# A change to a kernel

A Trainium2 kernel in raw Bass. Each change is traced through the code before it is run; then its result is given, and at the end why.

## The inputs

From the reference program:

~~~python
kernel_name = 'mk_conv_preact_d1_conv_nchw256_r2_d849b3'
_drawn_inputs = setup_inputs
def setup_inputs(seed: int=0):
    np.random.seed(seed)
    _w = jnp.asarray
    def _rec_inputs():
        import jax
        import jax.numpy as jnp
        _gk = jax.random.key(seed)
        x = -0.0002091 + 1 * jax.random.normal(jax.random.fold_in(_gk, 1), (32, 128, 56, 56), jnp.float32)
        return x
    x = _rec_inputs()
    def _L0_conv_setup():
        import jax, jax.numpy as jnp
        import numpy as np
        THRESHOLD = 0.05
        def _quantize(weight, Wp, Wn):
            max_val = jnp.max(jnp.abs(weight))
            safe_max = jnp.where(max_val > 0, max_val, jnp.ones_like(max_val))
            w_norm = jnp.where(max_val > 0, weight / safe_max, weight)
            delta = THRESHOLD * jnp.max(jnp.abs(w_norm))
            tern = jnp.where(w_norm > delta, 1.0, jnp.where(w_norm < -delta, -1.0, 0.0)).astype(weight.dtype)
            wq = jnp.where(tern > 0, Wp[0] * tern, jnp.where(tern < 0, Wn[0] * tern, tern))
            return wq
        key = jax.random.key(seed)
        k1, k2, k3 = jax.random.split(key, 3)
        x = jax.random.normal(k1, (32, 128, 56, 56), dtype=jnp.float32)
        weight = jax.random.normal(k2, (128, 128, 3, 3), dtype=jnp.float32) * 0.05
        bias = jax.random.normal(k3, (128,), dtype=jnp.float32) * 0.01
        Wp = jnp.ones((1,), dtype=jnp.float32)
        Wn = jnp.ones((1,), dtype=jnp.float32)
        return {'x': x, 'weight': weight, 'bias': bias, 'Wp': Wp, 'Wn': Wn}
    _L0_conv_all = _L0_conv_setup()
    _L0_conv_in = {k: v for k, v in _L0_conv_all.items() if k in ('weight', 'bias', 'Wp', 'Wn')}
    del _L0_conv_all
    return {'x': x, 'L0_conv_weight': _L0_conv_in['weight'], 'L0_conv_bias': _L0_conv_in['bias'], 'L0_conv_Wp': _L0_conv_in['Wp'], 'L0_conv_Wn': _L0_conv_in['Wn']}
def setup_inputs(seed=0):
    import zlib
    import numpy as np
    out = dict(_drawn_inputs(seed))
    spreads = {}
    factors = {'L0_conv_bias': 174.019}
    for name, (base, spread) in spreads.items():
        noise = np.random.default_rng([zlib.crc32(name.encode()), seed]).standard_normal(out[name].shape)
        drawn = base * np.exp(spread * noise) if base else spread * noise
        out[name] = jnp.asarray(drawn.astype(out[name].dtype))
    for name, factor in factors.items():
        out[name] = (out[name] * factor).astype(out[name].dtype)
    return out
~~~

## The kernel

This version passes the check below.

~~~python
from contextlib import ExitStack
import concourse.bass as bass
from concourse import mybir
P = 128
GROUPS = 32
EPS = 1e-5
THRESHOLD = 0.05
NORM_SCALE = 256.0
VAR_SCALE = (NORM_SCALE / 2) ** -2
X_BUFS = 4
HALVES = 2
C, D, A, B = range(4)
EVEN, ODD = range(2)
BANKS = 4
VAR_COL, MEAN_COL = 510, 511
HI, LO = range(2)
PSUM_BANK = 512
WARM_UP = 7
TURNS = (0.5, -0.5, -1.0)
ALU = mybir.AluOpType
ACT = mybir.ActivationFunctionType
F16 = mybir.dt.float16
F32 = mybir.dt.float32
I32 = mybir.dt.int32
AX_X = mybir.AxisListType.X
def conv_preact_kernel(nc, x, weight, bias, wp, wn, out):
    N_IMG, CH, H, W = x.shape
    TAPS = 3
    PAIRS = W // 2
    ROWS = H // HALVES
    COLS = ROWS * PAIRS
    BANK_ROWS = H // BANKS
    BANK_COLS = BANK_ROWS * PAIRS
    FIRST_ROWS = ROWS + 1
    GROUP_N = CH // GROUPS * H * W
    assert CH == P and weight.shape == (P, P, TAPS, TAPS) and H % HALVES == 0 and W % 2 == 0
    assert N_IMG % X_BUFS == 0 and N_IMG >= 2 * X_BUFS
    assert H % BANKS == 0 and BANKS % HALVES == 0 and BANK_COLS <= VAR_COL and TAPS * P <= PSUM_BANK
    x_dram = x.rearrange("n c h w -> n c (h w)")
    out_dram = out.rearrange("n c h w -> n c (h w)")
    with ExitStack() as ctx:
        def sb(name, shape, dt=F32):
            return ctx.enter_context(nc.sbuf_tensor(name, shape, dt))
        def sem(name):
            return ctx.enter_context(nc.semaphore(name))
        x_sb = [sb(f"x{b}", [P, H, W]) for b in range(X_BUFS)]
        plane = [sb(f"plane{j}", [P, H, PAIRS]) for j in range(4)]
        other_c = sb("other_c", [P, H, PAIRS])
        parts = sb("parts", [P, 2, 4, 2, H, PAIRS], F16)
        c_sb = sb("c_sb", [P, BANKS, BANK_ROWS, PAIRS])
        d_sb = sb("d_sb", [P, BANKS, BANK_ROWS, PAIRS])
        y_sb = [sb(f"y{b}", [P, H, W]) for b in range(X_BUFS)]
        junk = sb("junk", [P, H * W], F16)
        w_raw = y_sb[1][:].rearrange("p h w -> p (h w)")[:, 0:P * TAPS * TAPS]
        w_pos = sb("w_pos", [P, P, TAPS, TAPS], F16)
        w_neg = sb("w_neg", [P, P, TAPS, TAPS], F16)
        w_lhsT = sb("w_lhsT", [P, 4, TAPS, P], F16)
        turn = sb("turn", [P, len(TURNS), P], F16)
        ident = sb("ident", [P, P])
        group_mean = sb("group_mean", [P, P])
        w_absmax = sb("w_absmax", [P, 1])
        w_max = sb("w_max", [P, 1])
        above = sb("above", [P, 1])
        below = sb("below", [P, 1])
        bias_sb = sb("bias_sb", [P, 1])
        wp_sb = sb("wp_sb", [P, 1])
        wn_sb = sb("wn_sb", [P, 1])
        equal = sb("equal", [P, 1])
        differ = sb("differ", [1, 1], I32)
        no_bias = sb("no_bias", [P, 1])
        eps_sb = sb("eps_sb", [P, 1])
        neg_eps_sb = sb("neg_eps_sb", [P, 1])
        root_of_zero = sb("root_of_zero", [P, 1])
        out_scale = sb("out_scale", [P, 2, 2])
        sums = sb("sums", [P, X_BUFS, 2])
        first_sum = sb("first_sum", [P, 1])
        negmean = sb("negmean", [P, X_BUFS])
        neg2mean = sb("neg2mean", [P, X_BUFS])
        neg_var = sb("neg_var", [P, X_BUFS])
        std = sb("std", [P, X_BUFS])
        rstd0 = sb("rstd0", [P, X_BUFS])
        newton = sb("newton", [P, X_BUFS])
        norm_scale = sb("norm_scale", [P, X_BUFS])
        even_ps = ctx.enter_context(nc.psum_tensor("even_rows", [P, BANKS * PSUM_BANK], F32))
        odd_ps = ctx.enter_context(nc.psum_tensor("odd_rows", [P, BANKS * PSUM_BANK], F32))
        STATS_BANK = (BANKS - 1) * PSUM_BANK
        var_ps = even_ps[:, STATS_BANK + VAR_COL:STATS_BANK + VAR_COL + 1]
        mean_ps = even_ps[:, STATS_BANK + MEAN_COL:STATS_BANK + MEAN_COL + 1]
        stats_ps = even_ps[:, STATS_BANK + VAR_COL:STATS_BANK + MEAN_COL + 1]
        def product_ps(odd, b0=0, b1=BANKS):
            banks = (odd_ps if odd else even_ps)[:].rearrange("p (b c) -> p b c", c=PSUM_BANK)
            return banks[:, b0:b1, 0:BANK_COLS].rearrange("p b (r w) -> p b r w", w=PAIRS)
        x_loaded = [sem(f"x_loaded{b}") for b in range(X_BUFS)]
        last_output_loaded = sem("last_output_loaded")
        residual_added = [[sem(f"residual_added{b}_{h}") for h in range(HALVES)] for b in range(X_BUFS)]
        y_stored = [[sem(f"y_stored{b}_{h}") for h in range(HALVES)] for b in range(X_BUFS)]
        w_loaded = sem("w_loaded")
        scalars_loaded = sem("scalars_loaded")
        bias_loaded = sem("bias_loaded")
        consts_step = sem("consts_step")
        consts_ready = sem("consts_ready")
        w_max_local = sem("w_max_local")
        w_max_turned = sem("w_max_turned")
        half_x_loaded = sem("half_x_loaded")
        half_hi_ready = sem("half_hi_ready")
        half_lo_ready = sem("half_lo_ready")
        w_step = sem("w_step")
        flag_ready = sem("flag_ready")
        scale_ready = sem("scale_ready")
        zero_ready = sem("zero_ready")
        w_ternary = sem("w_ternary")
        w_turned = sem("w_turned")
        w_ready = sem("w_ready")
        last_w_ready = sem("last_w_ready")
        sum_ready = sem("sum_ready")
        mean_summed = sem("mean_summed")
        negmean_ready = sem("negmean_ready")
        sumsq_ready = sem("sumsq_ready")
        var_summed = sem("var_summed")
        var_ready = sem("var_ready")
        std_ready = sem("std_ready")
        rstd_ready = sem("rstd_ready")
        newton_ready = sem("newton_ready")
        scale_of_x_ready = sem("scale_of_x_ready")
        edges_ready = sem("edges_ready")
        plane_ready = [sem(f"plane_ready{j}") for j in range(4)]
        hi_ready = [sem(f"hi_ready{j}") for j in range(4)]
        lo_ready = [sem(f"lo_ready{j}") for j in range(4)]
        product_done = [sem(f"product_done{j}") for j in range(4)]
        c_ready = sem("c_ready")
        d_ready = sem("d_ready")
        even_done = sem("even_done")
        last_residual = sem("last_residual")
        half_residual_added = sem("half_residual_added")
        last_bank_done = [sem(f"last_bank_done{j}") for j in (EVEN, ODD)]
        first_rows_done = [sem(f"first_rows_done{j}") for j in (EVEN, ODD)]
        last_rows_done = [sem(f"last_rows_done{j}") for j in (EVEN, ODD)]
        last_rows_stored = sem("last_rows_stored")
        odd_done = sem("odd_done")
        def wait(eng, s, value):
            if not (isinstance(value, int) and value <= 0):
                eng.wait_ge(s, value)
        class Image:
            def __init__(self, q, j):
                self.buf = j % X_BUFS
                self.turn = q + j // X_BUFS
                self.pair = j % 2
                self.q, self.j = q, j
            def count(self, per=1, plus=0):
                return self.q * (per * X_BUFS) + (self.j * per + plus)
            def half(self, h, per=1, plus=0):
                return self.count(HALVES * per, h * per + plus)
        def slots(p, eng, emit, ahead=3):
            q0 = p * N_IMG // X_BUFS
            for k in range(-1, N_IMG + 1):
                emit(*[Image(q0, k + d) if 0 <= k + d < N_IMG else None for d in range(-1, ahead)])
        w_max_ps = odd_ps[:, PSUM_BANK:PSUM_BANK + P]
        def turned_ps(j):
            ps, bank = {C: (even_ps, 0), D: (even_ps, 1), A: (odd_ps, 2), B: (odd_ps, 3)}[j]
            return ps[:, bank * PSUM_BANK:bank * PSUM_BANK + TAPS * P]
        def plane_of(img, j):
            return other_c if j == C and img.pair else plane[j]
        def sum_of(img):
            k = (img.buf - 1) % X_BUFS
            return sums[:, k, 1:2]
        def b_slice(img):
            return slice(img.buf, img.buf + 1)
        def part(img, j, which):
            return parts[:, img.pair, j, which]
        def first_rows(t, h):
            return t[:, h * FIRST_ROWS:FIRST_ROWS + h * (H - FIRST_ROWS), :]
        def columns(t, odd):
            return t[:].rearrange("p h (w o) -> p h w o", o=2)[:, :, :, odd]
        def columns_of(t, b0, b1, odd):
            return t[:].rearrange("p (b r) (w o) -> p b r w o", b=BANKS, o=2)[:, b0:b1, :, :, odd]
        block = ctx.enter_context(nc.Block())
        @block.sync
        def _(sp):
            def run(p):
                def half_of(t, h):
                    return t[:, ROWS * h:ROWS * (h + 1), :].rearrange("p h w -> p (h w)")
                def in_dram(t, img, h):
                    return t[img.count(plus=-p * N_IMG)][:, h * 2 * COLS:(h + 1) * 2 * COLS]
                def residuals(img, h):
                    by_vector = img.buf == X_BUFS - 1 or h == 1 and img.buf == X_BUFS - 2
                    return (img.turn + 1) * 16 - 16 * p * by_vector
                def load(img, h, first=False):
                    loaded = half_x_loaded if first and h == 0 else x_loaded[img.buf]
                    sp.dma_start(half_of(x_sb[img.buf], h), in_dram(x_dram, img, h)).then_inc(loaded, 16)
                def x_free(img):
                    for of in plane_ready + [edges_ready, sumsq_ready]:
                        sp.wait_ge(of, img.count(plus=1 - X_BUFS))
                def store(img, h, by_vector=False):
                    if by_vector:
                        sp.wait_ge(half_residual_added, 1)
                    else:
                        sp.wait_ge(residual_added[img.buf][h], residuals(img, h))
                    sp.dma_start(in_dram(out_dram, img, h), half_of(y_sb[img.buf], h)).then_inc(y_stored[img.buf][h], 16)
                def store_last(img):
                    for of in first_rows_done:
                        sp.wait_ge(of, p + 1)
                    sp.dma_start(in_dram(out_dram, img, 0), half_of(y_sb[img.buf], 0)).then_inc(y_stored[img.buf][0], 16)
                    y = y_sb[img.buf][:].rearrange("p h w -> p (h w)")
                    to = out_dram[img.count(plus=-p * N_IMG)]
                    cut = 2 * COLS + 2 * BANK_COLS
                    for of in last_rows_done:
                        sp.wait_ge(of, p + 1)
                    sp.dma_start(to[:, 2 * COLS:cut], y[:, 2 * COLS:cut]).then_inc(y_stored[img.buf][1], 16)
                    sp.wait_ge(even_done, img.count(plus=1))
                    sp.wait_ge(odd_done, img.count(plus=1))
                    sp.dma_start(to[:, cut:], y[:, cut:]).then_inc(last_rows_stored, 16)
                def load_last_output(img):
                    for of in plane_ready + [edges_ready, sumsq_ready]:
                        sp.wait_ge(of, img.count(plus=1))
                    for h in range(HALVES):
                        sp.dma_start(half_of(x_sb[img.buf], h), in_dram(out_dram, img, h)).then_inc(last_output_loaded, 16)
                def emit(prev, now, nxt, far, third, fourth):
                    if nxt and not now:
                        for img in (nxt, far, third, fourth):
                            if img.buf != nxt.buf or img is nxt:
                                if p == 0 and img is far:
                                    sp.wait_ge(w_loaded, 16)
                                load(img, 0, first=img is nxt)
                                load(img, 1, first=img is nxt)
                    if now and fourth:
                        x_free(fourth)
                        load(fourth, 0)
                        load(fourth, 1)
                    if prev and now:
                        store(prev, 0)
                        store(prev, 1, by_vector=p == 0 and not nxt)
                    elif prev:
                        store_last(prev)
                    if p and now and nxt and not far:
                        load_last_output(nxt)
                slots(p, sp, emit, ahead=5)
            def all_stored(p):
                for b in range(X_BUFS):
                    for h in range(HALVES):
                        sp.wait_ge(y_stored[b][h], (p + 1) * N_IMG // X_BUFS * 16)
                sp.wait_ge(last_rows_stored, 16 * (p + 1))
            run(0)
            sp.wait_ge(flag_ready, 1)
            second_pass = sp.value_load(differ[0:1, 0:1], min_val=0, max_val=1)
            all_stored(0)
            with sp.If(second_pass != 0):
                run(1)
                all_stored(1)
        @block.gpsimd
        def _(pool):
            nc.gpsimd.memset(group_mean[:], -1.0 / GROUP_N).then_inc(consts_step, 1)
            nc.gpsimd.memset(ident[:], 0.0).then_inc(consts_step, 1)
            nc.gpsimd.memset(turn[:], 0.0).then_inc(consts_step, 1)
            pool.wait_ge(consts_step, 3)
            per = P // GROUPS
            g = group_mean[:].rearrange("p (g c) -> p g c", c=per)
            nc.gpsimd.affine_select(out=g, in_=g, compare_op=ALU.is_ge, fill=0.0, base=0,
                                    pattern=[[-per, GROUPS], [0, per]], channel_multiplier=1).then_inc(consts_step, 1)
            nc.gpsimd.affine_select(out=ident[:], in_=ident[:], compare_op=ALU.not_equal, fill=1.0, base=0,
                                    pattern=[[-1, P]], channel_multiplier=1).then_inc(consts_ready, 1)
            pool.wait_ge(consts_step, 4)
            nc.gpsimd.affine_select(out=g, in_=g, compare_op=ALU.is_ge, fill=0.0, base=per - 1,
                                    pattern=[[per, GROUPS], [0, per]], channel_multiplier=-1).then_inc(consts_ready, 1)
            for i, by in enumerate(TURNS):
                nc.gpsimd.affine_select(out=turn[:, i], in_=turn[:, i], compare_op=ALU.not_equal, fill=by, base=0,
                                        pattern=[[-1, P]], channel_multiplier=1).then_inc(consts_ready, 1)
            def run(p):
                def difference_b(img, h):
                    rows = slice(h * ROWS, (h + 1) * ROWS)
                    even = columns(x_sb[img.buf], EVEN)
                    ins = nc.gpsimd.tensor_tensor(plane[B][:, rows, 0:PAIRS - 1], even[:, rows, 0:PAIRS - 1],
                                                  even[:, rows, 1:], ALU.subtract)
                    if h:
                        ins.then_inc(plane_ready[B], 1)
                def first_half_b(img, now):
                    pool.wait_ge(x_loaded[img.buf], img.turn * 32 + 32)
                    wait(pool, lo_ready[B], img.count())
                    if now:
                        wait(pool, product_done[A], now.half(1, 1, 1))
                        pool.wait_ge(plane_ready[A], img.count(plus=1))
                    else:
                        pool.wait_ge(sum_ready, img.count(plus=1))
                    difference_b(img, 0)
                def second_half_b(img, prev):
                    if prev:
                        wait(pool, product_done[B], prev.half(1, 1, 1))
                    pool.wait_ge(lo_ready[D], img.count(plus=1))
                    difference_b(img, 1)
                def add_residual(img, h):
                    written = img.count(plus=1)
                    pool.wait_ge(consts_ready, 2 + len(TURNS))
                    pool.wait_ge(even_done, written)
                    pool.wait_ge(odd_done, written)
                    y = y_sb[img.buf][:, ROWS * h:ROWS * (h + 1), :].rearrange("p h w -> p (h w)")
                    of = (out_dram if p else x_dram)[img.count(plus=-p * N_IMG)][:, h * 2 * COLS:(h + 1) * 2 * COLS]
                    pool.dma_start(y, of, accum_op=ALU.add).then_inc(residual_added[img.buf][h], 16)
                def emit(prev, now, nxt, far):
                    if now:
                        second_half_b(now, prev)
                    if prev and now:
                        add_residual(prev, 0)
                        if nxt or p:
                            add_residual(prev, 1)
                    if nxt:
                        first_half_b(nxt, now)
                slots(p, pool, emit)
            run(0)
            pool.wait_ge(flag_ready, 1)
            with pool.If(pool.value_load(differ[0:1, 0:1], min_val=0, max_val=1) != 0):
                run(1)
        @block.scalar
        def _(act):
            act.dma_start(w_raw, weight.rearrange("o i h w -> o (i h w)")).then_inc(w_loaded, 16)
            act.dma_start(wp_sb[:], wp.rearrange("(a b) -> a b", a=1).broadcast_to([P, 1])).then_inc(scalars_loaded, 16)
            act.dma_start(wn_sb[:], wn.rearrange("(a b) -> a b", a=1).broadcast_to([P, 1])).then_inc(scalars_loaded, 16)
            act.dma_start(bias_sb[:], bias.rearrange("(c a) -> c a", a=1)).then_inc(bias_loaded, 16)
            act.wait_ge(zero_ready, 3)
            nc.scalar.activation(root_of_zero[:], no_bias[:], ACT.Sqrt)
            def run(p):
                def copy_turned_weights(js):
                    for j in js:
                        wait(act, product_done[j], p * N_IMG * HALVES)
                        act.wait_ge(w_turned, 4 * p + j + 1)
                        nc.scalar.activation(w_lhsT[:, j].rearrange("p k c -> p (k c)"), turned_ps(j),
                                             ACT.Copy).then_inc(last_w_ready, 1)
                def copy_c(img):
                    if p == 0:
                        act.wait_ge(scale_ready, 1)
                        act.wait_ge(bias_loaded, 16)
                    act.wait_ge(product_done[C], img.half(HALVES - 1, 1, 1))
                    wait(act, odd_done, img.count())
                    nc.scalar.activation(c_sb[:], product_ps(EVEN), ACT.Identity, bias=(no_bias if p else bias_sb)[:, 0:1],
                                         scale=out_scale[:, p, 0:1]).then_inc(c_ready, 1)
                def copy_d(img):
                    act.wait_ge(product_done[D], img.half(HALVES - 1, 1, 1))
                    wait(act, even_done, img.count())
                    nc.scalar.activation(d_sb[:], product_ps(ODD), ACT.Identity, bias=(no_bias if p else bias_sb)[:, 0:1],
                                         scale=out_scale[:, p, 1:2]).then_inc(d_ready, 1)
                def make_hi(img, j):
                    act.wait_ge(scale_of_x_ready, img.count(plus=1))
                    act.wait_ge(plane_ready[j], img.count(plus=1))
                    if j in (A, B):
                        act.wait_ge(edges_ready, img.count(plus=1))
                    wait(act, product_done[j], img.count(HALVES, -HALVES))
                    nc.scalar.activation(part(img, j, HI), plane_of(img, j)[:], ACT.Copy,
                                         scale=norm_scale[:, b_slice(img)]).then_inc(hi_ready[j], 1)
                def centre(img):
                    act.wait_ge(sum_ready, img.count(plus=1))
                    act.wait_ge(negmean_ready, img.count(plus=1))
                    c = plane_of(img, C)
                    nc.scalar.activation(c[:], c[:], ACT.Identity,
                                         bias=neg2mean[:, b_slice(img)]).then_inc(plane_ready[C], 1)
                def make_first_hi(img):
                    act.wait_ge(scale_of_x_ready, img.count(plus=1))
                    act.wait_ge(plane_ready[C], img.count(plus=1))
                    wait(act, product_done[C], img.count(HALVES, -HALVES))
                    for h, ready in ((0, half_hi_ready), (1, hi_ready[C])):
                        nc.scalar.activation(first_rows(part(img, C, HI), h), first_rows(plane_of(img, C), h), ACT.Copy,
                                             scale=norm_scale[:, b_slice(img)]).then_inc(ready, 1)
                def take_mean(img, first=False):
                    if first:
                        act.wait_ge(mean_summed, 2 * p + img.j + 1)
                    else:
                        act.wait_ge(var_summed, img.count())
                    b = b_slice(img)
                    nc.scalar.activation(neg2mean[:, b], mean_ps, ACT.Copy, scale=2.0)
                    nc.scalar.activation(negmean[:, b], mean_ps, ACT.Copy).then_inc(negmean_ready, 1)
                def edges(img):
                    act.wait_ge(negmean_ready, img.count(plus=1))
                    for j in (A, B):
                        wait(act, lo_ready[j], img.count())
                    xs, bias = x_sb[img.buf], negmean[:, b_slice(img)]
                    nc.scalar.activation(plane[A][:, :, 0], xs[:, :, 1], ACT.Identity, bias=bias)
                    nc.scalar.activation(plane[B][:, :, PAIRS - 1], xs[:, :, W - 2], ACT.Identity,
                                         bias=bias).then_inc(edges_ready, 1)
                def sum_squares(img):
                    act.wait_ge(negmean_ready, img.count(plus=1))
                    nc.scalar.activation(junk[:], x_sb[img.buf][:].rearrange("p h w -> p (h w)"), ACT.Square,
                                         bias=negmean[:, b_slice(img)],
                                         accum_out=sums[:, img.buf, 0:1]).then_inc(sumsq_ready, 1)
                def root(img):
                    act.wait_ge(var_summed, img.count(plus=1))
                    b = b_slice(img)
                    nc.scalar.activation(neg_var[:, b], var_ps, ACT.Identity, bias=neg_eps_sb[:],
                                         scale=VAR_SCALE).then_inc(var_ready, 1)
                    nc.scalar.activation(std[:, b], var_ps, ACT.Sqrt, bias=eps_sb[:],
                                         scale=-VAR_SCALE).then_inc(std_ready, 1)
                def emit(prev, now, nxt, far):
                    first_slot, second_slot = not now and not prev, now and not prev
                    if first_slot:
                        take_mean(nxt, first=True)
                        sum_squares(nxt)
                        edges(nxt)
                        root(nxt)
                        centre(nxt)
                        make_first_hi(nxt)
                        take_mean(far, first=True)
                        make_hi(nxt, D)
                    elif now:
                        if second_slot:
                            copy_turned_weights((A, B))
                            make_hi(now, A)
                        if nxt:
                            sum_squares(nxt)
                        make_hi(now, B)
                        copy_c(now)
                        if nxt:
                            root(nxt)
                        if far:
                            take_mean(far)
                        copy_d(now)
                        if nxt:
                            centre(nxt)
                            make_hi(nxt, C)
                            make_hi(nxt, D)
                            edges(nxt)
                            make_hi(nxt, A)
                slots(p, act, emit)
            run(0)
            act.wait_ge(flag_ready, 1)
            with act.If(act.value_load(differ[0:1, 0:1], min_val=0, max_val=1) != 0):
                for h in range(HALVES):
                    act.wait_ge(y_stored[1][h], N_IMG // X_BUFS * 16)
                act.dma_start(w_raw, weight.rearrange("o i h w -> o (i h w)")).then_inc(w_loaded, 16)
                run(1)
        @block.vector
        def _(dve):
            nc.vector.memset(eps_sb[:], EPS * VAR_SCALE).then_inc(zero_ready, 1)
            nc.vector.memset(neg_eps_sb[:], -EPS * VAR_SCALE).then_inc(zero_ready, 1)
            nc.vector.memset(no_bias[:], 0.0).then_inc(zero_ready, 1)
            steps = [0]
            def step(ins):
                steps[0] += 1
                ins.then_inc(w_step, 1)
                dve.wait_ge(w_step, steps[0])
            pos = w_pos[:].rearrange("p c h w -> p (c h w)")
            neg = w_neg[:].rearrange("p c h w -> p (c h w)")
            def local_max():
                dve.wait_ge(w_loaded, 16)
                nc.vector.tensor_reduce(w_absmax[:], w_raw, AX_X, ALU.max,
                                        apply_absolute_value=True).then_inc(w_max_local, 1)
            def ternary_weights():
                dve.wait_ge(scalars_loaded, 32)
                nc.vector.tensor_tensor(equal[:], wp_sb[:], wn_sb[:], ALU.is_equal).then_inc(w_step, 1)
                steps[0] += 1
                dve.wait_ge(w_max_turned, 1)
                step(nc.vector.tensor_reduce(w_max[:], w_max_ps, AX_X, ALU.max))
                nc.vector.tensor_scalar(above[:], w_max[:], THRESHOLD, None, ALU.mult)
                step(nc.vector.tensor_scalar(below[:], w_max[:], -THRESHOLD, None, ALU.mult))
                step(nc.vector.tensor_scalar(neg, w_raw, below[:], equal[:], ALU.is_lt, ALU.mult))
                nc.vector.scalar_tensor_tensor(pos, w_raw, above[:], neg, ALU.is_gt, ALU.subtract).then_inc(w_ternary, 1)
            def negative_weights():
                dve.wait_ge(w_loaded, 32)
                dve.wait_ge(w_ternary, 1)
                nc.vector.tensor_scalar(neg, w_raw, below[:], None, ALU.is_lt).then_inc(w_ternary, 1)
            def output_scales():
                nc.vector.tensor_tensor(differ[:], wp_sb[0:1, :], wn_sb[0:1, :], ALU.not_equal).then_inc(flag_ready, 1)
                nc.vector.tensor_scalar(out_scale[:, 0, 0:1], wp_sb[:], 1.0 / NORM_SCALE, None, ALU.mult)
                nc.vector.tensor_scalar(out_scale[:, 0, 1:2], wp_sb[:], -1.0 / NORM_SCALE, None, ALU.mult)
                nc.vector.tensor_scalar(out_scale[:, 1, 0:1], wn_sb[:], -1.0 / NORM_SCALE, None, ALU.mult)
                nc.vector.tensor_scalar(out_scale[:, 1, 1:2], wn_sb[:], 1.0 / NORM_SCALE, None, ALU.mult).then_inc(scale_ready, 1)
            def run(p):
                def turned_weights(js):
                    for j in js:
                        wait(dve, product_done[j], p * N_IMG * HALVES)
                        dve.wait_ge(w_turned, 4 * p + j + 1)
                        nc.vector.tensor_copy(w_lhsT[:, j].rearrange("p k c -> p (k c)"), turned_ps(j)).then_inc(w_ready, 1)
                def plane_free(img, j):
                    dve.wait_ge(x_loaded[img.buf], img.turn * 32 + 32)
                    wait(dve, lo_ready[j], img.count())
                def make_c(img):
                    dve.wait_ge(x_loaded[img.buf], img.turn * 32 + 32)
                    wait(dve, lo_ready[C], img.count(plus=-1))
                    xs = x_sb[img.buf]
                    nc.vector.scalar_tensor_tensor(plane_of(img, C)[:], columns(xs, EVEN), 1.0, columns(xs, ODD), ALU.mult, ALU.add,
                                                   accum_out=sum_of(img)).then_inc(sum_ready, 1)
                def make_first_c(img, h):
                    if h == 0:
                        dve.wait_ge(half_x_loaded, 16 * (p + 1))
                        wait(dve, lo_ready[C], img.count(plus=-1))
                    else:
                        dve.wait_ge(x_loaded[img.buf], img.turn * 32 + 32)
                    xs, rows = x_sb[img.buf], slice(h * ROWS, (h + 1) * ROWS)
                    ins = nc.vector.scalar_tensor_tensor(plane_of(img, C)[:, rows], columns(xs, EVEN)[:, rows], 1.0, columns(xs, ODD)[:, rows],
                                                         ALU.mult, ALU.add,
                                                         accum_out=sum_of(img) if h else first_sum[:])
                    if h == 0:
                        ins.then_inc(x_loaded[img.buf], 16)
                    else:
                        ins.then_inc(sum_ready, 1)
                def make_first_d(img, h):
                    plane_free(img, D)
                    rows = slice(h * ROWS, (h + 1) * ROWS)
                    ins = nc.vector.tensor_tensor(plane[D][:, rows], columns(x_sb[img.buf], ODD)[:, rows],
                                                  columns(x_sb[img.buf], EVEN)[:, rows], ALU.subtract)
                    if h:
                        ins.then_inc(plane_ready[D], 1)
                def make_d(img):
                    plane_free(img, D)
                    xs = x_sb[img.buf]
                    nc.vector.tensor_tensor(plane[D][:], columns(xs, ODD), columns(xs, EVEN),
                                            ALU.subtract).then_inc(plane_ready[D], 1)
                def make_a(img):
                    plane_free(img, A)
                    odd = columns(x_sb[img.buf], ODD)
                    nc.vector.tensor_tensor(plane[A][:, :, 1:], odd[:, :, 1:], odd[:, :, 0:PAIRS - 1],
                                            ALU.subtract).then_inc(plane_ready[A], 1)
                def first_rstd(img):
                    b = b_slice(img)
                    dve.wait_ge(std_ready, img.count(plus=1))
                    nc.vector.reciprocal(rstd0[:, b], std[:, b]).then_inc(rstd_ready, 1)
                def newton_factor(img):
                    b = b_slice(img)
                    dve.wait_ge(rstd_ready, img.count(plus=1))
                    dve.wait_ge(var_ready, img.count(plus=1))
                    nc.vector.scalar_tensor_tensor(newton[:, b], neg_var[:, b], rstd0[:, b], rstd0[:, b],
                                                   ALU.mult, ALU.mult).then_inc(newton_ready, 1)
                def scale_of_x(img):
                    b = b_slice(img)
                    dve.wait_ge(newton_ready, img.count(plus=1))
                    nc.vector.scalar_tensor_tensor(norm_scale[:, b], newton[:, b], 3.0, rstd0[:, b],
                                                   ALU.add, ALU.mult).then_inc(scale_of_x_ready, 1)
                def rstd_of_x(img):
                    first_rstd(img)
                    newton_factor(img)
                    scale_of_x(img)
                def make_lo(img, j):
                    dve.wait_ge(hi_ready[j], img.count(plus=1))
                    nc.vector.scalar_tensor_tensor(part(img, j, LO), plane_of(img, j)[:], norm_scale[:, b_slice(img)],
                                                   part(img, j, HI), ALU.mult,
                                                   ALU.subtract).then_inc(lo_ready[j], 1)
                def make_first_lo(img):
                    for h, hi, lo in ((0, half_hi_ready, half_lo_ready), (1, hi_ready[C], lo_ready[C])):
                        dve.wait_ge(hi, p + 1 if h == 0 else img.count(plus=1))
                        nc.vector.scalar_tensor_tensor(first_rows(part(img, C, LO), h), first_rows(plane_of(img, C), h),
                                                       norm_scale[:, b_slice(img)], first_rows(part(img, C, HI), h),
                                                       ALU.mult, ALU.subtract).then_inc(lo, 1)
                def output_rows(img, odd):
                    prod, other, ready, done = ((A, d_sb, d_ready, even_done), (B, c_sb, c_ready, odd_done))[odd]
                    dve.wait_ge(product_done[prod], img.half(HALVES - 1, 1, 1))
                    dve.wait_ge(ready, img.count(plus=1))
                    for h in range(HALVES):
                        wait(dve, y_stored[img.buf][h], img.turn * 16)
                    nc.vector.scalar_tensor_tensor(columns_of(y_sb[img.buf], 0, BANKS, odd), product_ps(odd),
                                                   out_scale[:, p, 0:1], other[:], ALU.mult, ALU.add).then_inc(done, 1)
                def add_half_residual(img):
                    dve.wait_ge(x_loaded[img.buf], img.turn * 32 + 32)
                    dve.wait_ge(even_done, img.count(plus=1))
                    dve.wait_ge(odd_done, img.count(plus=1))
                    y, x = [t[img.buf][:, ROWS:2 * ROWS, :] for t in (y_sb, x_sb)]
                    nc.vector.tensor_tensor(y, y, x, ALU.add).then_inc(half_residual_added, 1)
                def add_last_residual(img, h, odd):
                    if p:
                        dve.wait_ge(last_output_loaded, 32)
                    t, ready = ((d_sb, d_ready), (c_sb, c_ready))[odd]
                    dve.wait_ge(ready, img.count(plus=1))
                    b = slice(2 * h, 2 * h + 2)
                    nc.vector.tensor_tensor(t[:, b], t[:, b], columns_of(x_sb[img.buf], 2 * h, 2 * h + 2, odd), ALU.add).then_inc(last_residual, 1)
                def last_output_rows(img, b0, b1, odd, done):
                    prod, other = ((A, d_sb), (B, c_sb))[odd]
                    if b1 % 2:
                        dve.wait_ge(last_bank_done[odd], p + 1)
                    else:
                        dve.wait_ge(product_done[prod], img.half(b1 // 2 - 1, 1, 1))
                    dve.wait_ge(last_residual, 4 * p + 2 * (b0 // 2) + odd + 1)
                    wait(dve, y_stored[img.buf][b0 // 2], img.turn * 16)
                    nc.vector.scalar_tensor_tensor(columns_of(y_sb[img.buf], b0, b1, odd), product_ps(odd, b0, b1), out_scale[:, p, 0:1], other[:, b0:b1],
                                                   ALU.mult, ALU.add).then_inc(done, 1)
                def emit(prev, now, nxt, far):
                    first_slot, second_slot = not now and not prev, now and not prev
                    if first_slot:
                        if p == 0:
                            local_max()
                        make_first_c(nxt, 0)
                        make_first_c(nxt, 1)
                        if p == 0:
                            ternary_weights()
                        make_first_d(nxt, 0)
                        make_c(far)
                        rstd_of_x(nxt)
                        turned_weights((C, D))
                        make_first_d(nxt, 1)
                        make_first_lo(nxt)
                    elif now:
                        if second_slot:
                            make_a(now)
                        make_lo(now, D)
                        if prev:
                            output_rows(prev, ODD)
                        if second_slot and p == 0:
                            output_scales()
                        make_lo(now, A)
                        if far:
                            make_c(far)
                        make_lo(now, B)
                        if nxt:
                            first_rstd(nxt)
                            make_d(nxt)
                            newton_factor(nxt)
                            make_a(nxt)
                            scale_of_x(nxt)
                            output_rows(now, EVEN)
                            make_lo(nxt, C)
                        else:
                            if p == 0:
                                add_half_residual(prev)
                            for odd in (EVEN, ODD):
                                add_last_residual(now, 0, odd)
                            last_output_rows(now, 0, 2, EVEN, first_rows_done[EVEN])
                            last_output_rows(now, 0, 2, ODD, first_rows_done[ODD])
                            for odd in (EVEN, ODD):
                                add_last_residual(now, 1, odd)
                            last_output_rows(now, 2, 3, EVEN, last_rows_done[EVEN])
                            last_output_rows(now, 2, 3, ODD, last_rows_done[ODD])
                            last_output_rows(now, 3, 4, EVEN, even_done)
                            last_output_rows(now, 3, 4, ODD, odd_done)
                slots(p, dve, emit)
            run(0)
            with dve.If(dve.value_load(differ[0:1, 0:1], min_val=0, max_val=1) != 0):
                negative_weights()
                run(1)
        @block.tensor
        def _(pe):
            def run(p):
                def turn_max():
                    pe.wait_ge(w_max_local, 1)
                    nc.tensor.transpose(w_max_ps, w_absmax[:].broadcast_to([P, P]), ident[:]).then_inc(w_max_turned, 1)
                def turn_weights(of):
                    pe.wait_ge(w_ternary, p + 1)
                    taps = {C: ((0, 0), (1, 0), (2, 0)), D: ((0, 1), (1, 0), (2, 1)), A: ((0, 2),), B: ((2, 2),)}
                    for j in of:
                        for kh in range(TAPS):
                            for n, (kw, t) in enumerate(taps[j]):
                                ins = nc.tensor.matmul(turned_ps(j)[:, kh * P:(kh + 1) * P],
                                                       (w_neg if p else w_pos)[:, :, kh, kw], turn[:, t],
                                                       start=n == 0, stop=n == len(taps[j]) - 1)
                        ins.then_inc(w_turned, 1)
                def warm_up():
                    for _ in range(WARM_UP):
                        nc.tensor.matmul(odd_ps[:, 0:TAPS * P], turn[:, 0],
                                         turn[:].rearrange("p k c -> p (k c)"), start=True, stop=True)
                def sum_first_mean(img):
                    pe.wait_ge(sum_ready, img.count(plus=1))
                    nc.tensor.matmul(mean_ps, group_mean[:], first_sum[:], start=True, stop=False)
                    nc.tensor.matmul(mean_ps, group_mean[:], sum_of(img), start=False,
                                     stop=True).then_inc(mean_summed, 1)
                def sum_second_mean(img):
                    pe.wait_ge(sum_ready, img.count(plus=1))
                    nc.tensor.matmul(mean_ps, group_mean[:], sum_of(img), start=False, stop=True,
                                     skip_group_check=True).then_inc(mean_summed, 1)
                def sum_stats(img, ahead, start=False):
                    pe.wait_ge(sumsq_ready, img.count(plus=1))
                    if ahead:
                        pe.wait_ge(sum_ready, ahead.count(plus=1))
                    to = stats_ps if ahead else var_ps
                    of = sums[:, img.buf, :] if ahead else sums[:, img.buf, 0:1]
                    nc.tensor.matmul(to, group_mean[:], of, start=start, stop=True,
                                     skip_group_check=not start).then_inc(var_summed, 1)
                def multiply(img, prod, b, done=None):
                    odd = prod in (D, B)
                    for kh, which in ((1, HI), (0, HI), (0, LO), (2, HI), (2, LO), (1, LO)):
                        r0 = max(b * BANK_ROWS, 1 - kh)
                        r1 = min((b + 1) * BANK_ROWS, H + 1 - kh)
                        ins = nc.tensor.matmul(product_ps(odd, b, b + 1)[:, 0, r0 - b * BANK_ROWS:r1 - b * BANK_ROWS, :],
                                               w_lhsT[:, prod, kh, :], part(img, prod, which)[:, r0 + kh - 1:r1 + kh - 1, :],
                                               start=(kh, which) == (1, HI) and prod in (C, D), stop=(kh, which) == (1, LO),
                                               skip_group_check=prod in (A, B))
                    if b % 2:
                        ins.then_inc(product_done[prod], 1)
                    elif done:
                        ins.then_inc(done, 1)
                def emit(prev, now, nxt, far):
                    first_slot, second_slot = not now and not prev, now and not prev
                    if first_slot:
                        wait(pe, odd_done, nxt.count())
                        wait(pe, even_done, nxt.count())
                        if p == 0:
                            turn_max()
                        sum_first_mean(nxt)
                        pe.wait_ge(negmean_ready, nxt.count(plus=1))
                        turn_weights((C,))
                        sum_stats(nxt, None, start=True)
                        turn_weights((D, A, B))
                        pe.wait_ge(std_ready, nxt.count(plus=1))
                        sum_second_mean(far)
                        warm_up()
                        pe.wait_ge(negmean_ready, far.count(plus=1))
                    if second_slot:
                        pe.wait_ge(w_ready, 2 * p + 2)
                    if now:
                        wait(pe, even_done, now.count())
                        if second_slot:
                            pe.wait_ge(half_lo_ready, p + 1)
                        else:
                            pe.wait_ge(lo_ready[C], now.count(plus=1))
                        multiply(now, C, 0)
                        multiply(now, C, 1)
                        if second_slot:
                            pe.wait_ge(lo_ready[C], now.count(plus=1))
                        multiply(now, C, 2)
                        multiply(now, C, 3)
                        wait(pe, odd_done, now.count())
                        pe.wait_ge(lo_ready[D], now.count(plus=1))
                        multiply(now, D, 0)
                        multiply(now, D, 1)
                        if second_slot:
                            pe.wait_ge(last_w_ready, 2 * p + 2)
                        multiply(now, D, 2)
                        multiply(now, D, 3)
                        pe.wait_ge(c_ready, now.count(plus=1))
                        if nxt:
                            sum_stats(nxt, far)
                        pe.wait_ge(lo_ready[A], now.count(plus=1))
                        multiply(now, A, 0)
                        multiply(now, A, 1)
                        if nxt:
                            multiply(now, A, 2)
                            pe.wait_ge(std_ready, nxt.count(plus=1))
                            if far:
                                pe.wait_ge(negmean_ready, far.count(plus=1))
                            multiply(now, A, 3)
                        pe.wait_ge(lo_ready[B], now.count(plus=1))
                        pe.wait_ge(d_ready, now.count(plus=1))
                        multiply(now, B, 0)
                        multiply(now, B, 1)
                        if not nxt:
                            multiply(now, A, 2, done=last_bank_done[EVEN])
                        multiply(now, B, 2, done=None if nxt else last_bank_done[ODD])
                        if not nxt:
                            multiply(now, A, 3)
                        multiply(now, B, 3)
                slots(p, pe, emit)
            pe.wait_ge(consts_ready, 2 + len(TURNS))
            run(0)
            pe.wait_ge(flag_ready, 1)
            with pe.If(pe.value_load(differ[0:1, 0:1], min_val=0, max_val=1) != 0):
                run(1)
_INS = ['x', 'L0_conv_weight', 'L0_conv_bias', 'L0_conv_Wp', 'L0_conv_Wn']
def kernel(**inputs):
    import numpy as _np
    import concourse.bacc as _bacc
    from concourse import mybir as _mybir
    from concourse.bass_utils import run_bass_kernel_spmd as _run
    nc = _bacc.Bacc("TRN2", target_bir_lowering=False, num_devices=1)
    arrays, args = {}, []
    for name in _INS:
        a = _np.ascontiguousarray(inputs[name])
        arrays[f"in_{name}_dram"] = a
        args.append(nc.dram_tensor(f"in_{name}_dram", a.shape, _mybir.dt.from_np(a.dtype), kind="ExternalInput").ap())
    shape = inputs['x'].shape
    args.append(nc.dram_tensor("out_0_dram", shape, _mybir.dt.float32, kind="ExternalOutput").ap())
    conv_preact_kernel(nc, *args)
    r = _run(nc, [arrays], core_ids=[0])
    return r.results[0]["out_0_dram"]
~~~

## The check

Each version is built for the chip and then run in the instruction-level simulator with its race detector on. The run must end, and the outputs must be finite and agree with the reference within bounds. A version can fail by a data race, a semaphore race, a deadlock, NaN or inf, wrong values, a read of memory that it has not written, or a refusal by the build. The simulator fills memory that was never written with NaN and refuses most reads of bytes that still belong to an earlier tile.

## Change 1, to the kernel above

~~~diff
--- before.py
+++ after.py
@@ -273,17 +273,16 @@
                     if h:
                         ins.then_inc(plane_ready[B], 1)
                 def first_half_b(img, now):
-                    pool.wait_ge(x_loaded[img.buf], img.turn * 32 + 32)
                     wait(pool, lo_ready[B], img.count())
                     if now:
+                        pool.wait_ge(x_loaded[img.buf], img.turn * 32 + 32)
                         wait(pool, product_done[A], now.half(1, 1, 1))
                         pool.wait_ge(plane_ready[A], img.count(plus=1))
                     else:
-                        pool.wait_ge(sum_ready, img.count(plus=1))
+                        pool.wait_ge(half_x_loaded, 16 * (p + 1))
                     difference_b(img, 0)
                 def second_half_b(img, prev):
-                    if prev:
-                        wait(pool, product_done[B], prev.half(1, 1, 1))
+                    wait(pool, product_done[B], prev.half(1, 1, 1))
                     pool.wait_ge(lo_ready[D], img.count(plus=1))
                     difference_b(img, 1)
                 def add_residual(img, h):
@@ -295,7 +294,7 @@
                     of = (out_dram if p else x_dram)[img.count(plus=-p * N_IMG)][:, h * 2 * COLS:(h + 1) * 2 * COLS]
                     pool.dma_start(y, of, accum_op=ALU.add).then_inc(residual_added[img.buf][h], 16)
                 def emit(prev, now, nxt, far):
-                    if now:
+                    if prev and now:
                         second_half_b(now, prev)
                     if prev and now:
                         add_residual(prev, 0)
@@ -402,8 +401,8 @@
                             make_hi(now, A)
                         if nxt:
                             sum_squares(nxt)
+                        copy_c(now)
                         make_hi(now, B)
-                        copy_c(now)
                         if nxt:
                             root(nxt)
                         if far:
@@ -500,6 +499,10 @@
                     xs = x_sb[img.buf]
                     nc.vector.tensor_tensor(plane[D][:], columns(xs, ODD), columns(xs, EVEN),
                                             ALU.subtract).then_inc(plane_ready[D], 1)
+                def make_last_rows_of_b(img):
+                    even = columns(x_sb[img.buf], EVEN)
+                    nc.vector.tensor_tensor(plane[B][:, ROWS:, 0:PAIRS - 1], even[:, ROWS:, 0:PAIRS - 1], even[:, ROWS:, 1:],
+                                            ALU.subtract).then_inc(plane_ready[B], 1)
                 def make_a(img):
                     plane_free(img, A)
                     odd = columns(x_sb[img.buf], ODD)
@@ -529,12 +532,12 @@
                     nc.vector.scalar_tensor_tensor(part(img, j, LO), plane_of(img, j)[:], norm_scale[:, b_slice(img)],
                                                    part(img, j, HI), ALU.mult,
                                                    ALU.subtract).then_inc(lo_ready[j], 1)
-                def make_first_lo(img):
-                    for h, hi, lo in ((0, half_hi_ready, half_lo_ready), (1, hi_ready[C], lo_ready[C])):
-                        dve.wait_ge(hi, p + 1 if h == 0 else img.count(plus=1))
-                        nc.vector.scalar_tensor_tensor(first_rows(part(img, C, LO), h), first_rows(plane_of(img, C), h),
-                                                       norm_scale[:, b_slice(img)], first_rows(part(img, C, HI), h),
-                                                       ALU.mult, ALU.subtract).then_inc(lo, 1)
+                def make_first_lo(img, h):
+                    hi, lo = ((half_hi_ready, half_lo_ready), (hi_ready[C], lo_ready[C]))[h]
+                    dve.wait_ge(hi, img.count(plus=1) if h else p + 1)
+                    nc.vector.scalar_tensor_tensor(first_rows(part(img, C, LO), h), first_rows(plane_of(img, C), h),
+                                                   norm_scale[:, b_slice(img)], first_rows(part(img, C, HI), h),
+                                                   ALU.mult, ALU.subtract).then_inc(lo, 1)
                 def output_rows(img, odd):
                     prod, other, ready, done = ((A, d_sb, d_ready, even_done), (B, c_sb, c_ready, odd_done))[odd]
                     dve.wait_ge(product_done[prod], img.half(HALVES - 1, 1, 1))
@@ -579,23 +582,27 @@
                         make_c(far)
                         rstd_of_x(nxt)
                         turned_weights((C, D))
+                        make_first_lo(nxt, 0)
                         make_first_d(nxt, 1)
-                        make_first_lo(nxt)
+                        make_first_lo(nxt, 1)
                     elif now:
                         if second_slot:
                             make_a(now)
                         make_lo(now, D)
                         if prev:
                             output_rows(prev, ODD)
-                        if second_slot and p == 0:
-                            output_scales()
+                        if second_slot:
+                            make_last_rows_of_b(now)
+                            if p == 0:
+                                output_scales()
                         make_lo(now, A)
                         if far:
                             make_c(far)
+                        if nxt:
+                            make_d(nxt)
                         make_lo(now, B)
                         if nxt:
                             first_rstd(nxt)
-                            make_d(nxt)
                             newton_factor(nxt)
                             make_a(nxt)
                             scale_of_x(nxt)
~~~

### Trace

1. The diff, hunk by hunk.
- `first_half_b`: the `x_loaded` wait moves into `if now`; the first image's wait on `sum_ready` becomes `half_x_loaded >= 16*(p+1)`. Buffers x_sb[0] and plane[B] rows 0..27.
- `second_half_b`: the `if prev` guard goes; the call is now made only under `if prev and now`. Semaphores product_done[B], lo_ready[D], plane_ready[B].
- Scalar `emit`: `copy_c(now)` goes ahead of `make_hi(now, B)`. PSUM even banks, c_sb, parts B.
- New vector function `make_last_rows_of_b`: reads x_sb, writes plane[B] rows 28..55, columns 0..26, increments plane_ready[B].
- `make_first_lo` takes `h`; the two halves straddle `make_first_d(nxt, 1)`.
- Vector `emit`: `make_last_rows_of_b(now)` in the second slot, after `make_lo(now, D)`; `make_d(nxt)` goes ahead of `make_lo(now, B)`.

2. Does the first image's half load cover the new pool read? `load(img, 0, first=True)` fills x_sb[0] rows 0..27 and adds 16 to `half_x_loaded`. `difference_b(img, 0)` reads `even[:, rows, ...]` with rows 0..27 only. In pass 0 the wait is 16, in pass 1 it is 32, and only one such DMA runs per pass, so the wait needs its full count. The read side is closed by `pool.wait_ge(half_x_loaded, 16 * (p + 1))`.

3. Is plane[B] free when pool writes image 0's first half? In pass 0, `wait(pool, lo_ready[B], img.count())` has value 0 and is skipped; nothing wrote the plane earlier. In pass 1 the value is 32, the last make_lo of B in pass 0, which itself followed hi_ready[B]. Free in both.

4. Is the vector read in `make_last_rows_of_b` legal and loaded? The operands are fp32 SBUF tensors, [128, 28, 27] each, all starting at partition 0, so the two inputs share a start quadrant. The vector queue has already met `x_loaded[0] >= 32` in `make_first_c(nxt, 1)`, where 16 come from the vector's own half-0 increment and 16 from the second-half DMA. Rows 28..55 are thus loaded. Column 27 of plane[B] belongs to `edges` on the scalar engine, and the new write stops at column 26. For pass 1, plane[B] was last read by the vector's own make_lo and by the make_hi behind hi_ready. No fault there.

5. Who announces image 0's plane[B] now? In `difference_b`, the increment is under `if h: ins.then_inc(plane_ready[B], 1)`. The h = 0 instruction has none. Before the change, pool issued h = 0 and h = 1 for every image, and the h = 1 instruction on that same queue carried the increment. After the change, image 0 gets:
- pool, slot k = -1: `first_half_b(image 0, None)` writes rows 0..27, no increment;
- pool, slot k = 0: now = image 0, prev = None, so `if prev and now:` is false and `second_half_b` is not called;
- vector, slot k = 0: `make_last_rows_of_b(image 0)` writes rows 28..55 and makes plane_ready[B] = 1.

So plane_ready[B] >= 1 says nothing about the pool's write of rows 0..27.

6. Does another edge lead from that pool write to its reader? The reader is `make_hi(now, B)` for image 0, on the scalar engine, which takes `plane_of(img, j)[:]`, all 56 rows. Its waits are `scale_of_x_ready >= 1` (vector), `plane_ready[B] >= 1` (now vector), `edges_ready >= 1` (scalar), and a product_done wait that is skipped because the value is negative. None comes from pool.

7. Could a wait reach pool transitively? Pool's increments are consts_step and consts_ready (both before `run`), plane_ready[B] in `second_half_b`, and residual_added from its DMA. After image 0's first half, the next pool work in slot 0 is `first_half_b(image 1, image 0)`, again without an increment, behind product_done[A] >= 2 and plane_ready[A] >= 2. The first later increment is `second_half_b(image 1, image 0)` in slot 1, behind product_done[B] >= 2. That value needs multiply B of image 0, which needs lo_ready[B] >= 1, which needs the very make_hi in question. So the first pool signal after the write comes after the read. No edge exists from write to read.

8. Could the vector's new instruction wait on pool in some other way? `make_last_rows_of_b` has no wait of its own. Its predecessors on the queue wait for w_loaded, scalars_loaded, w_max_turned, x_loaded, std_ready, w_turned and hi_ready, all from DMA, tensor or scalar. The Trainium skill's overview says that engines have their own instruction streams and synchronise only through semaphores. The race stands: the pool write of plane[B] rows 0..27 against the scalar read in make_hi(B).

9. More reads share the same gap. `make_lo(now, B)` on vector reads plane[B] behind hi_ready[B], so it is equally unordered with pool. The reload of x_sb[0] for image 4 goes through `x_free`, which needs plane_ready[B] >= 1; this no longer covers pool's read of x_sb[0] rows 0..27, so the DMA write is unordered with that read as well.

10. Can two engines incrementing plane_ready[B] confuse a wait? Image 0's increment is the vector's; image 1's is pool's and lies behind product_done[B] >= 2, hence behind the wait on value 1 having been met. Values 1 and 2 cannot be swapped. In pass 1 the vector's increment for image 32 follows its own make_lo(B) of image 31, which followed pool's increment. No semaphore race from the shared counter.

11. Does anything deadlock? `copy_c` in slot 0 waits for scale_ready, bias_loaded and product_done[C] >= 2. scale_ready comes from output_scales, issued before make_lo(A) and after make_lo(D), whose hi was made in the first slot. PE's C product needs lo_ready[C] and w_ready, both from the first slot. `make_first_lo(nxt, 0)` needs half_hi_ready, made after plane_ready[C] and scale_of_x; ACT issues both C halves before make_hi(D), so the later `make_first_d(nxt, 1)` is not needed for them. `make_d(nxt)` needs x_loaded of nxt and the vector's own earlier lo_ready[D]; it overwrites plane[D] only after make_lo(now, D). No cycle appears.

12. Is the remaining reorder safe in memory? `copy_c` and `make_hi(B)` touch disjoint tensors, and c_sb is still guarded by `wait(act, odd_done, img.count())`. In the last slot the calls keep the same guards. `second_half_b` always has a real `prev` now, so dropping the guard raises nothing.

13. Weighing. No build fault, deadlock or semaphore race was found. The unordered pair in steps 5 to 8 exists on every schedule, in the first working slot of pass 0. In time pool probably finishes rows 0..27 long before make_hi(B), so values could well come out right, but the ordering is absent and the race detector is on. The forecast is a data race on plane[B] rows 0..27, pool write against scalar read, with the x_sb[0] reload next.

Verdict before the run: it fails with a data race (chance of passing: 5 in 100).

### Result

The version failed with a data race.

~~~text
RaceCondition: Single-core race (core 0)
WRITE(x0) without proper synchronization with prior op READ(x0) which is Pool instruction #15, but this WRITE is only synchronized with Pool instructions through #14. The current op is SDMA packets on HWDGE queue of SP (qSPDynamicHW) engines 0,1,2,3,4,5,6,7,8,9,10,11,12,13,14,15 (#8 on engine 0).
Prior Instruction I-844 :  PL TensorTensor wait:S[half_x_loaded]>=16 out=[dt.float32@plane3_set:[[1568, 128], [28, 28], [1, 27]]] in=[dt.float32@x0_set:[[3136, 128], [56, 28], [2, 27]], dt.float32@x0_set+2:[[3136, 128], [56, 28], [2, 27]]] op=AluOpType.subtract 
Current Instruction I-67 :  SP DMACopy wait:S[sumsq_ready]>=1 out=[dt.float32@x0_set:[[3136, 128], [1, 1568]]] in=[dt.float32@in_x_dram_set+1605632:[[3136, 128], [1, 1568]]] queue=qSPDynamicHW mode=Copy oob_is_err=True cce_op=AluOpType.bypass single_packet=False ant_dge_precooked=True  update:S[x_loaded0]+=16
~~~

## Trying a fix

Step 9 found this fault: I-844 is Pool instruction #15, the h = 0 subtract reading x0, and I-67 is image 4's load(img, 0). Step 5 names the missing increment. One repair is a Pool signal that the vector awaits before raising plane_ready[B], covering every reader.

~~~diff
--- before.py
+++ after.py
@@ -124,4 +124,5 @@
         scale_of_x_ready = sem("scale_of_x_ready")
         edges_ready = sem("edges_ready")
+        first_rows_of_b_ready = sem("first_rows_of_b_ready")
         plane_ready = [sem(f"plane_ready{j}") for j in range(4)]
         hi_ready = [sem(f"hi_ready{j}") for j in range(4)]
@@ -266,5 +267,5 @@
                                         pattern=[[-1, P]], channel_multiplier=1).then_inc(consts_ready, 1)
             def run(p):
-                def difference_b(img, h):
+                def difference_b(img, h, first=False):
                     rows = slice(h * ROWS, (h + 1) * ROWS)
                     even = columns(x_sb[img.buf], EVEN)
@@ -273,4 +274,6 @@
                     if h:
                         ins.then_inc(plane_ready[B], 1)
+                    elif first:
+                        ins.then_inc(first_rows_of_b_ready, 1)
                 def first_half_b(img, now):
                     wait(pool, lo_ready[B], img.count())
@@ -281,5 +284,5 @@
                     else:
                         pool.wait_ge(half_x_loaded, 16 * (p + 1))
-                    difference_b(img, 0)
+                    difference_b(img, 0, first=not now)
                 def second_half_b(img, prev):
                     wait(pool, product_done[B], prev.half(1, 1, 1))
@@ -501,4 +504,5 @@
                                             ALU.subtract).then_inc(plane_ready[D], 1)
                 def make_last_rows_of_b(img):
+                    dve.wait_ge(first_rows_of_b_ready, p + 1)
                     even = columns(x_sb[img.buf], EVEN)
                     nc.vector.tensor_tensor(plane[B][:, ROWS:, 0:PAIRS - 1], even[:, ROWS:, 0:PAIRS - 1], even[:, ROWS:, 1:],
~~~

The Pool half now completes before the vector raises plane_ready[B], so make_hi, make_lo and the x0 reload all follow it. The new count rises once per pass, matching p + 1. Pool's first half waits only on the half load and the previous pass, so no cycle is expected. The remaining risk is a second fault in the reordered scalar or vector calls that the first one hid; their existing guards appear sufficient. Chance of passing: 88 in 100.

The patched version passed the check.

The run confirms that the simulator finds no race or deadlock in pass 0; pass 1 was not executed, and the patched version was not run on a chip. The patch cures the fault with one increment and one wait. It gives up the overlap of the vector's rows 28..55 with a Pool half still running. Waits in `make_hi` and `x_free` would keep that, at two places, so the vector's wait is one repair and not the only one. No run tested a hunk alone.

## Why change 1 failed

A completion count covers only the work ordered before its increment. `x_free` and `make_hi` take `plane_ready[B]` as covering both halves of image 0. Before the change, `second_half_b` followed the first half on Pool's queue and carried that increment, so it did.

The code decides this. The Trainium skill's architecture page says engines run in parallel and unsynchronised access is a real hazard, so a chip is exposed too; whether the timing would ever go wrong there is not run.

The trace in hindsight. Steps 5 to 8 decided it for plane[B]. Step 8's list of waits is incomplete and its "all from DMA, tensor or scalar" is too narrow: the vector also waits on its own `w_step`, `rstd_ready` and `newton_ready`, and half of the `x_loaded[0]` count is its own. None of the signals left out comes from Pool, so the conclusion stands. Step 9 named the reported pair, the x_sb[0] reload against Pool's read; step 13 ranked the plane[B] pair ahead of it, "with the x_sb[0] reload next", but the message reports the reload. One repair closes both.

Step 11 holds: `make_lo(now, D)` needs the hi that `make_hi(nxt, D)` makes in the first slot. The run of the patched version bears out steps 10 and 11 for pass 0 in the simulator; Wp equals Wn in these inputs, so pass 1 was not executed.

To carry over. When half of a tensor's work moves to another engine and the completion count moves with it, check that the half left behind is still ordered, through its own signal or that of a later compute instruction or drain on its queue, before the readers of its output and before whoever overwrites its input.
